# A change to a kernel

A Trainium2 kernel in raw Bass for eight cores. Each change is traced through the code before it is run; then its result is given, and at the end why.

## The inputs

From the reference program:

~~~python
kernel_name = 'mk_seq_postln_d1_jaxref_1024_4cdcf6'
def setup_inputs(seed: int = 0):
    np.random.seed(seed)
    _w = jnp.asarray
    def _L0_attn_setup():
        import jax, jax.numpy as jnp
        import numpy as np
        D_MODEL = 1024
        N_HEADS = 16
        def get_freqs(seq, n_dim):
            inv = 1.0 / 10000.0 ** (jnp.arange(0, n_dim, 2, dtype=jnp.float32) / n_dim)
            pos = jnp.arange(seq, dtype=jnp.float32)
            return pos[:, None] * inv[None, :]
        def rope(x, freq):
            xf = x.astype(jnp.float32)
            x1 = xf[..., 0::2]
            x2 = xf[..., 1::2]
            cos = jnp.cos(freq)[None, :, None, :]
            sin = jnp.sin(freq)[None, :, None, :]
            r1 = x1 * cos - x2 * sin
            r2 = x1 * sin + x2 * cos
            out = jnp.stack([r1, r2], axis=-1).reshape(x.shape)
            return out.astype(x.dtype)
        key = jax.random.key(seed)
        k1, k2, k3, k4, k5 = jax.random.split(key, 5)
        batch, seq = (2, 2048)
        x = jax.random.normal(k1, (batch, seq, D_MODEL), dtype=jnp.float16)
        scale = jnp.float16(0.02)
        qw = jax.random.normal(k2, (D_MODEL, D_MODEL), dtype=jnp.float16) * scale
        kw = jax.random.normal(k3, (D_MODEL, D_MODEL), dtype=jnp.float16) * scale
        vw = jax.random.normal(k4, (D_MODEL, D_MODEL), dtype=jnp.float16) * scale
        ow = jax.random.normal(k5, (D_MODEL, D_MODEL), dtype=jnp.float16) * scale
        return {'x': x, 'qw': qw, 'kw': kw, 'vw': vw, 'ow': ow}
    _L0_attn_in = _L0_attn_setup()
    def _L0_ffn_setup():
        import jax, jax.numpy as jnp
        import numpy as np
        H = 1024
        I = 4096
        E = 4
        LN_EPS = 1e-12
        def _layer_norm(x, gamma, beta, eps=LN_EPS):
            mu = jnp.mean(x, axis=-1, keepdims=True)
            var = jnp.mean(jnp.square(x - mu), axis=-1, keepdims=True)
            return (x - mu) * jax.lax.rsqrt(var + eps) * gamma + beta
        key = jax.random.key(seed)
        ks = jax.random.split(key, 8)
        B, S = (4, 512)
        scale = 0.02
        return {'hidden_states': jax.random.normal(ks[0], (B, S, H), jnp.float32), 'W_router': jax.random.normal(ks[1], (H, E), jnp.float32) * scale, 'W1': jax.random.normal(ks[2], (E, H, I), jnp.float32) * scale, 'b1': jax.random.normal(ks[3], (E, I), jnp.float32) * scale, 'Wo': jax.random.normal(ks[4], (I, H), jnp.float32) * scale, 'bo': jax.random.normal(ks[5], (H,), jnp.float32) * scale, 'ln_gamma': jnp.ones((H,), jnp.float32), 'ln_beta': jnp.zeros((H,), jnp.float32)}
    _L0_ffn_in = _L0_ffn_setup()
    _d = {
        "L0_attn_x": _L0_attn_in["x"],
        "L0_attn_qw": _L0_attn_in["qw"],
        "L0_attn_kw": _L0_attn_in["kw"],
        "L0_attn_vw": _L0_attn_in["vw"],
        "L0_attn_ow": _L0_attn_in["ow"],
        "L0_ffn_W_router": _L0_ffn_in["W_router"],
        "L0_ffn_W1": _L0_ffn_in["W1"],
        "L0_ffn_b1": _L0_ffn_in["b1"],
        "L0_ffn_Wo": _L0_ffn_in["Wo"],
        "L0_ffn_bo": _L0_ffn_in["bo"],
        "L0_ffn_ln_gamma": _L0_ffn_in["ln_gamma"],
        "L0_ffn_ln_beta": _L0_ffn_in["ln_beta"],
    }
    _x0 = _d["L0_attn_x"]
    _d["L0_attn_x"] = jax.random.normal(jax.random.fold_in(jax.random.key(seed), 1), (16, 2048, 1024), dtype=_x0.dtype)
    del _x0
    return _d
~~~

## The kernel

This version passes the check below. Parts that the changes do not touch are left out, as marked.

~~~python
import numpy as np
import concourse.bass as bass
import concourse.mybir as mybir
from concourse.bass_utils import run_bass_kernel_spmd
F32 = mybir.dt.float32
F16 = mybir.dt.float16
I32 = mybir.dt.int32
U8 = mybir.dt.uint8
AF = mybir.ActivationFunctionType
ALU = mybir.AluOpType
AX = mybir.AxisListType
D = 1024
S = 2048
NSEQ = 2
T = NSEQ * S
NT = T // 128
NH = 16
NCH = 8
TG = 512
NTG = S // TG
NP = NH // 2
NGR = NTG * NP
NE = 4
DFF = 4096
NIC = DFF // 128
SCALE = 1.0 / 32.0
MASKVAL = -60000.0
LN_EPS_OUT = 1e-5
LN_EPS_IN = 1e-12
NBIG = 16
NSMALL = 3
NB = NBIG + NSMALL
NST = 2 * NBIG + NSMALL
SLOTS = 128 * NST
CAP = 212832
FREE0 = 3072
# ... lines 37 to 39 left out
    def __init__(self, nc, base, lo, hi):
        self.nc, self.base, self.at, self.hi = nc, base, lo, hi
    def alloc(self, name, shape, dtype):
        per_part = int(np.prod(shape[1:])) * mybir.dt.size(dtype)
        h = self.nc.alloc_sbuf_tensor_at(name, list(shape), dtype, offset=self.base + self.at)
        self.at += (per_part + 31) // 32 * 32
        assert self.at <= self.hi, (name, self.at, self.hi)
        return h
def build():
    nc = bass.Bass("TRN2", target_bir_lowering=False)
    xT_d = nc.dram_tensor("xT", [D, T], F16, kind="ExternalInput").ap()
    xrows_d = nc.dram_tensor("xrows", [T, D], F16, kind="ExternalInput").ap()
    qw_d = nc.dram_tensor("qwq", [4, 128, NCH * 256], F16, kind="ExternalInput").ap()
    kw_d = nc.dram_tensor("kwq", [4, 128, NCH * 256], F16, kind="ExternalInput").ap()
    vw_d = nc.dram_tensor("vwh", [2, 128, NCH * 512], F16, kind="ExternalInput").ap()
    ow_d = nc.dram_tensor("oww", [D, D], F16, kind="ExternalInput").ap()
    wrb_d = nc.dram_tensor("wrb", [128, NE * D], F32, kind="ExternalInput").ap()
    w1_d = nc.dram_tensor("w1r", [NIC, 4, 128, 1024], F32, kind="ExternalInput").ap()
    b1_d = nc.dram_tensor("b1c", [128, 128], F32, kind="ExternalInput").ap()
    wo_d = nc.dram_tensor("wor", [NIC, 128, D], F32, kind="ExternalInput").ap()
    bo_d = nc.dram_tensor("bor", [128, D], F32, kind="ExternalInput").ap()
    gam_d = nc.dram_tensor("gamt", [128, D], F32, kind="ExternalInput").ap()
    bet_d = nc.dram_tensor("bett", [128, D], F32, kind="ExternalInput").ap()
    out_d = nc.dram_tensor("out", [T + SLOTS, D], F32, kind="ExternalOutput").ap()
    x1f_d = nc.dram_tensor("x1f", [T, D], F32, kind="Internal").ap()
    sums_d = nc.dram_tensor("sums", [2, 1024], F32, kind="Internal").ap()
    rec_d = nc.dram_tensor("recs", [2, 1024], F32, kind="Internal").ap()
    gd_d = nc.dram_tensor("gd", [NST, 128, NIC, 2, 128], F16, kind="Internal").ap()
# ... lines 68 to 70 left out
    cc_d = nc.inline_tensor(np.tile(np.cos(freq), (4, 1)).astype(np.float32), "cc_c")
    ss_d = nc.inline_tensor(np.tile(np.sin(freq), (4, 1)).astype(np.float32), "ss_c")
# ... lines 73 to 92 left out
    backing = nc.alloc_sbuf_tensor("backing", [128, CAP], U8)
    base = nc.lookup_mloc(backing).addr
    RP = Region(nc, base, 0, FREE0)
    attc_s = RP.alloc("attc", [128, 640], F16)
    id16_s, id64_s, mskt_s, mskq_s, ones_s = (attc_s[:, 128 * i:128 * i + 128] for i in range(5))
    id32_s = RP.alloc("id32", [128, 128], F32)
# ... lines 99 to 101 left out
    idg_s = RP.alloc("idg", [128, NST], I32)
    ids_s = RP.alloc("ids", [128, NST], I32)
# ... lines 104 to 108 left out
    RA = Region(nc, base, FREE0, E0)
    qT_s = [RA.alloc(f"qT{p}", [128, S], F16) for p in range(NP)]
    kT_s = [RA.alloc(f"kT{p}", [128, S], F16) for p in range(NP)]
    vp_s = RA.alloc("vp", [128, 12 * 1040], F16)
    vf_s = RA.alloc("vf", [128, 4 * 1040], F32)
    RX = Region(nc, base, E0, E1)
    xts_s = [RX.alloc("xts0", [128, NCH * TG], F16)]
    wqk_s = [[RX.alloc(f"w{n}0", [128, NCH * 256], F16) for n in "qk"]]
    wv_s = RX.alloc("wv", [128, NCH * 512], F16)
    rt1_s = RX.alloc("rt1", [128, 2 * TG], F32)
    rt2_s = RX.alloc("rt2", [128, 2 * TG], F32)
    vst_s = [RX.alloc(f"vst{i}", [128, 512], F16) for i in range(2)]
    RX = Region(nc, base, E1, CAP)
# ... lines 122 to 126 left out
    RE = Region(nc, base, E0, E1)
    e32_s = [RE.alloc(f"e32_{i}", [128, 1024], F32) for i in range(3)]
    ef_s = [RE.alloc(f"ef_{i}", [128, 1024], F32) for i in range(2)]
    ehi_s = [RE.alloc(f"ehi_{i}", [128, 1024], F16) for i in range(3)]
    elo_s = [RE.alloc(f"elo_{i}", [128, 1024], F16) for i in range(3)]
    crow_s = [RE.alloc(f"crow{i}", [65, TG], F16) for i in range(3)]
    RE = Region(nc, base, E1, CAP)
    raw_s = [RE.alloc(f"raw{i}", [65, 1024], F32) for i in range(3)]
    bc_s = RE.alloc("bc", [64, 1024], F32)
# ... lines 136 to 142 left out
    RF = Region(nc, base, FREE0, CAP)
# ... lines 144 to 151 left out
    X1 = RF.at
# ... lines 153 to 155 left out
    rows_s = [RF.alloc(f"rows{i}", [128, D], F32) for i in range(2)]
    G0 = RF.at
    gf_s = [RF.alloc(f"gf{i}", [128, 256], F32) for i in range(3)]
    gst_s = [RF.alloc(f"gst{i}", [128, 512], F16) for i in range(3)]
    b1b_s = RF.alloc("b1b", [128, NB * NIC], F32)
    RR = Region(nc, base, XL0, X1)
    wrb_s = RR.alloc("wrbs", [128, NE * D], F32)
    junk_s = [RR.alloc(f"junk{e}", [128, D], F32) for e in range(NE)]
    b1_s = RR.alloc("b1", [128, 128], F32)
    kc_s = RR.alloc("kc", [128, kc_np.shape[1]], F32)
    tri_s = RR.alloc("tri", [128, 256], F16)
    lg_s = RR.alloc("lg", [128, NT * NE], F32)
    ge_s = RR.alloc("ge", [128, NT * NE], F32)
    mx_s = RR.alloc("mx", [128, NT], F32)
    oh_s = RR.alloc("oh", [128, NT * NE], F32)
# ... lines 171 to 184 left out
    rh_s = RR.alloc("rh", [128, NT * 2 * NST], F16)
    idf_s = RR.alloc("idf", [128, 4 * NST], F32)
    b1w_s = RR.alloc("b1w", [128, NB * NIC], F32)
    RX = Region(nc, base, X0, XL0)
    xr_s = [RX.alloc(f"xr{i}", [128, D], F32) for i in range(4)]
    RW = Region(nc, base, X0, X1)
    woh_s = RW.alloc("woh", [128, NIC * D], F16)
    wol_s = RW.alloc("wol", [128, NIC * D], F16)
    y_s = [RW.alloc(f"y{i}", [128, D], F32) for i in range(2)]
# ... lines 194 to 196 left out
    gam_s, bet_s = [nc.alloc_sbuf_tensor_at(n, [128, D], F32,
                                            offset=base + X1 + 32768 + i * 4096)
                    for i, n in enumerate(("gams", "bets"))]
    bo_s = nc.alloc_sbuf_tensor_at("bos", [128, D], F32, offset=base + G0)
    PA = nc.alloc_psum_tensor("PA", [128, 2048], F32)
    PB = nc.alloc_psum_tensor("PB", [128, 1024], F32)
    PC = nc.alloc_psum_tensor("PC", [128, 1024], F32)
    def sem(name):
        return nc.alloc_semaphore(name=f"sem_{name}")
# ... lines 206 to 212 left out
    d_su, d_sl, d_rs, d_bc = sem("d_su"), sem("d_sl"), sem("d_rs"), sem("d_bc")
    d_x1st = [sem(f"d_x1st{i}") for i in range(2)]
    d_rc = sem("d_rc")
    d_xr = [sem(f"d_xr{i}") for i in range(4)]
    d_rows = [sem(f"d_rows{i}") for i in range(2)]
    d_slab = [sem(f"d_slab{i}") for i in range(2)]
    d_gst = [sem(f"d_gst{i}") for i in range(3)]
    d_gt = [[sem(f"d_gt{i}_{q}") for q in range(4)] for i in range(2)]
# ... lines 221 to 233 left out
    lg_v, oh_v, rank_t, bin_v, rh_v, id_t, id_v = (
        sem("lg_v"), sem("oh_v"), sem("rank_t"), sem("bin_v"), sem("rh_v"), sem("id_t"),
        sem("id_v"))
    tr_t, trh_s, trl_v = sem("tr_t"), sem("trh_s"), sem("trl_v")
# ... lines 238 to 240 left out
    xb_p, rb_p = sem("xb_p"), sem("rb_p")
# ... lines 242 to 245 left out
    def group(s, g):
        return s * NGR + g
    def n_units(g):
        return 4 * (g // NP) + 4
    def unit0(s, g):
        qg, p = g // NP, g % NP
        return s * 320 + NP * 2 * qg * (qg + 1) + p * n_units(g)
    def unit_cols(g, kt):
        return max(0, kt - 4 * (g // NP)) * 128
    def split(n):
        return n % 4 != 3
    def splits(n):
        return n + 1 - (n + 1) // 4
    def split_unit(a):
        return a // 3 * 4 + a % 3
    def v_tile(kt):
        k, v = (splits(kt) - 1, vp_s) if split(kt) else (kt // 4, vf_s)
        return v[:, k * 1040:(k + 1) * 1040]
    def both(t):
        return t[:, :].rearrange("p (h c) -> p h c", h=2)
    def chunk(g, i):
        return i - 4 if g % NP == 2 and g > NP and 4 <= i < 8 else None
    TASKS = [(g, k) for g in range(NGR) for k in range(n_units(g))]
    WHEN, LAST_AT = {}, {}
# ... lines 270 to 282 left out
    def ready(g, i, after):
        return [a for a, m in LAST_AT.items() if m == unit0(0, g) + i - after]
    def next_unit(g, i):
        return (g, i + 1) if i + 1 < n_units(g) else (g + 1, 0)
    def units():
        return [(g, i) for g in range(NGR) for i in range(n_units(g))]
    LAG = 3
    def kc(name):
        o, n = KO[name]
        return kc_s[:, o:o + n]
    def bin_tiles(b):
        return [2 * b, 2 * b + 1] if b < NBIG else [NBIG + b]
    def bin_cols(b):
        return (256 * b, 256) if b < NBIG else (256 * NBIG + 128 * (b - NBIG), 128)
    NG = NIC * NB
    def sync_prog(E):
        for dst, srcp in ((attc_s, att_d.ap()), (id32_s, id32_d.ap())):
            E.dma_start(out=dst[:], in_=srcp).then_inc(d_const, 16)
        def xts_load(s, tg):
            c = s * S + tg * TG
            E.dma_start(out=xts_s[tg][:].rearrange("p (d t) -> p d t", d=NCH),
                        in_=xT_d[:, c:c + TG].rearrange("(d p) t -> p d t", p=128)
                        ).then_inc(d_xts[tg], 16)
        def angles(tg):
            for dst, srcp in ((ccs_s, cc_d.ap()), (sss_s, ss_d.ap())):
                E.dma_start(out=dst[:, tg * TG:(tg + 1) * TG],
                            in_=srcp[:, tg * TG:(tg + 1) * TG]).then_inc(d_cs[tg], 16)
        def wqk_load(s, qd):
            if 4 * s + qd >= 2:
                E.wait_ge(proj_t, 32 * s + 8 * (qd - 1))
            for w, src in enumerate((qw_d, kw_d)):
                E.dma_start(out=wqk_s[qd % 2][w][:], in_=src[qd]).then_inc(d_wqk[qd % 2], 16)
        def first_loads(s):
            if s:
                E.wait_ge(pv_t, 320 * s)
            wqk_load(s, 0)
            xts_load(s, 0)
            E.dma_start(out=wv_s[:], in_=vw_d[0]).then_inc(d_wv, 16)
        def x1_out(s, k):
            for t in range(s * 16 + 4 * k, s * 16 + 4 * k + 4):
                E.wait_ge(x1_v, t + 1)
                E.dma_start(out=x1f_d[t * 128:(t + 1) * 128, :],
                            in_=z_s[t % 2][:]).then_inc(d_x1st[t % 2], 16)
        def rotated_out(s, qd, w):
            n = (s * 4 + qd) * 2 + w
            E.wait_ge(rope_v, 4 * (n + 1))
            for j in range(2):
                dst = (qT_s, kT_s)[w][2 * qd + j]
                for hh in range(2):
                    for eo in range(2):
                        r = 64 * j + 32 * hh
                        E.dma_start(out=dst[64 * hh + 32 * eo:64 * hh + 32 * eo + 32, :],
                                    in_=ro_s[w][r:r + 32, eo * S:(eo + 1) * S]
                                    ).then_inc(d_ro[w], 16)
        def sums_out(s, g):
            G = group(s, g)
            E.wait_ge(raw_k, G + 1)
            E.dma_start(out=sums_d[G % 2:G % 2 + 1, :], in_=raw_s[G % 3][64:65, :]).then_inc(d_su, 16)
            E.wait_ge(d_su, 16 * (G + 1))
            if G >= 2:
                E.wait_ge(rc_v, G - 1)
            E.dma_start(out=sm_in[G % 2][:],
                        in_=sums_d[G % 2:G % 2 + 1, :].rearrange("a (p c) -> (a p) c", c=8)
                        ).then_inc(d_sl, 16)
        def recips_back(s, g):
            G = group(s, g)
            E.wait_ge(rc_v, G + 1)
            E.dma_start(out=rec_d[G % 2:G % 2 + 1, :].rearrange("a (p c) -> (a p) c", c=8),
                        in_=sm_rc[G % 2][:]).then_inc(d_rs, 16)
            E.wait_ge(d_rs, 16 * (G + 1))
            if G:
                E.wait_ge(mul_p, G)
            E.dma_start(out=bc_s[:], in_=rec_d[G % 2:G % 2 + 1, :].broadcast_to([64, 1024])
                        ).then_inc(d_bc, 16)
        def residual_rows(s, k, half):
            for tt in (2 * half, 2 * half + 1):
                t = s * 16 + 4 * k + tt
                if t >= 2:
                    E.wait_ge(z_v, t - 1)
                E.dma_start(out=xrow_s[t % 2][:], in_=xrows_d[t * 128:(t + 1) * 128, :]
                            ).then_inc(d_xrow[t % 2], 16)
        for s in range(NSEQ):
            if s == 0:
                first_loads(0)
            else:
# ... lines 368 to 372 left out
                    xts_load(s, tg)
                angles(tg)
            wqk_load(s, 1)
            for qd in range(4):
                if qd in (1, 2):
                    rotated_out(s, qd - 1, 0)
                    rotated_out(s, qd - 1, 1)
                    wqk_load(s, qd + 1)
                if qd == 2:
                    E.wait_ge(vproj_t, 32 * s + 16)
                    E.dma_start(out=wv_s[:], in_=vw_d[1]).then_inc(d_wv, 16)
            for qd in (2, 3):
                rotated_out(s, qd, 0)
                rotated_out(s, qd, 1)
            E.wait_ge(vproj_t, 32 * (s + 1))
# ... lines 388 to 410 left out
        def w1_load(k):
            if k >= 2:
                E.wait_ge(sll_v, 2 * (k - 1))
            E.dma_start(out=stage_s[k % 2][:], in_=w1_d[k // 4, k % 4]).then_inc(d_slab[k % 2], 16)
        w1_load(0)
        w1_load(1)
        for t in range(NT):
            if t >= 4:
                E.wait_ge(lg_v, t - 3)
            E.dma_start(out=xr_s[t % 4][:],
                        in_=x1f_d[t * 128:(t + 1) * 128, :]).then_inc(d_xr[t % 4], 16)
        for k in range(2, NIC * 4):
            w1_load(k)
        def g_joint(q):
            last = (8 * q + 7) * NB + 1
            for i in range(3):
                E.wait_ge(d_gst[i], 16 * ((last - i) // 3 + 1))
            if q < 2:
                E.wait_ge(ff_t, NG if q else (NIC - 1) * NB)
            else:
                E.wait_ge(joint_t, q - 1)
            for st in range(4):
                E.dma_start(out=gt_s[q % 2][:, st * 2048:(st + 1) * 2048],
                            in_=gd_d[st, :, 8 * q:8 * q + 8].rearrange("p a h c -> p (a h c)")
                            ).then_inc(d_gt[q % 2][st], 16)
        def g_load(st):
# ... lines 437 to 442 left out
            else:
                E.wait_ge(y_t, max(4, st - 1))
            for q in range(4):
                E.dma_start(out=gt_s[st % 2][:, q * 2048:(q + 1) * 2048],
# ... lines 447 to 459 left out
        for st in range(4, NST):
            g_load(st)
    def pool_prog(E):
        def lows(s, g, kt):
            n = unit0(s, g) + kt
            if split(n):
                a = splits(n) - 1
                c0 = unit_cols(g, kt)
                E.wait_ge(exp_s, n + 1)
                E.wait_ge(hi_s, a + 1)
                if a >= 3:
                    E.wait_ge(pv_t, split_unit(a - 3) + 1)
                E.tensor_tensor(both(elo_s[a % 3])[:, :, c0:512], both(e32_s[a % 3])[:, :, c0:512],
                                both(ehi_s[a % 3])[:, :, c0:512], ALU.subtract).then_inc(lo_p, 1)
        def normalize(s, g, step):
            G, p = group(s, g), g % NP
            raw = raw_s[G % 3]
            if step == 0:
                E.wait_ge(d_bc, 16 * (G + 1))
                if G:
                    E.wait_ge(atl_p, G)
                E.tensor_tensor(t32_s[0:64, :], raw[0:64, 0:512], bc_s[:, 0:512], ALU.mult)
            elif step == 1:
                E.drain()
                E.tensor_tensor(t32_s[64:128, :], raw[0:64, 512:1024], bc_s[:, 512:1024],
                                ALU.mult).then_inc(mul_p, 1)
                E.wait_ge(mul_p, G + 1)
            elif step == 2:
                if g >= NP:
                    E.wait_ge(ow_t, s * 16 + 4 * (g // NP))
                E.tensor_copy(athi_s[p][:], t32_s[:]).then_inc(ath_p, 1)
            else:
                E.wait_ge(ath_p, G + 1)
                E.tensor_tensor(atlo_s[p][:], t32_s[:], athi_s[p][:],
                                ALU.subtract).then_inc(atl_p, 1)
        for s in range(NSEQ):
            E.wait_ge(vproj_t, 32 * (s + 1))
# ... lines 497 to 505 left out
                            normalize(s, a, step)
        def row_gather(st):
            E.indirect_dma_start(
                rows_s[st % 2][:], None, x1f_d[:, :],
                IndirectOffsetOnAxis(idg_s[:, st:st + 1], 0)).then_inc(d_rows[st % 2], 16)
        def bin_gather(b):
            for st in bin_tiles(b):
                if st >= 2:
                    E.wait_ge(tr_t, st - 1)
                row_gather(st)
        def g_store(ic, b):
            G = ic * NB + b
            t0, n = bin_tiles(b)[0], len(bin_tiles(b))
            E.wait_ge(gl_v, G + 1)
            E.dma_start(out=gd_d[t0:t0 + n, :, ic].rearrange("t p h c -> p t (h c)"),
                        in_=gst_s[G % 3][:, 0:256 * n].rearrange("p (t x) -> p t x", t=n)
                        ).then_inc(d_gst[G % 3], 16)
        E.wait_ge(id_v, 1)
        for i in range(2):
            E.wait_ge(d_x1st[i], 16 * 8 * NSEQ)
        bin_gather(0)
        bin_gather(1)
        for ic in range(NIC):
            for b in range(NB):
                if ic == 0 and b + 2 < NB:
                    bin_gather(b + 2)
                g_store(ic, b)
        for i in range(3):
            E.wait_ge(d_gst[i], 16 * ((NG - 1 - i) // 3 + 1))
        E.dma_start(out=bo_s[:], in_=bo_d).then_inc(d_bo, 16)
        E.wait_ge(ff_t, NG)
        E.wait_ge(d_tail, 32)
        E.wait_ge(d_bo, 16)
        def out_scatter(st):
            E.wait_ge(out_v, st + 1)
            E.indirect_dma_start(
                out_d[:, :], IndirectOffsetOnAxis(ids_s[:, st:st + 1], 0),
                y_s[st % 2][:], None).then_inc(d_out[st % 2], 16)
        for st in range(NST):
            if st >= 2:
                E.wait_ge(ty_v, st - 1)
            else:
                E.wait_ge(trl_v, NST)
            row_gather(st)
            E.wait_ge(d_rows[st % 2], 16 * ((NST - st % 2 + 1) // 2 + st // 2 + 1))
            if st >= 2:
                E.wait_ge(d_out[st % 2], 16 * (st // 2))
            E.tensor_tensor(y_s[st % 2][:], rows_s[st % 2][:], bo_s[:], ALU.add).then_inc(xb_p, 1)
            E.wait_ge(xb_p, st + 1)
            E.tensor_tensor(rows_s[st % 2][:], rows_s[st % 2][:], bet_s[:],
                            ALU.add).then_inc(rb_p, 1)
            if st:
                out_scatter(st - 1)
        out_scatter(NST - 1)
        for i in range(2):
            E.wait_ge(d_out[i], 16 * ((NST - i + 1) // 2))
    def tensor_prog(E):
        E.wait_ge(d_const, 16 * 2)
        def qk_task(s, qd, w, tg):
            u = s * 32 + qd * 8 + w * 4 + tg
            ps = PA[:, (u % 2) * 1024:(u % 2) * 1024 + 1024]
            if w == 0 and tg == 0:
                E.wait_ge(d_wqk[qd % 2], 32 * (2 * s + qd // 2 + 1))
            if qd == 0 and w == 0:
                E.wait_ge(d_xts[tg], 16 * (s + 1))
            if u >= 2:
                E.wait_ge(rope_rd, u - 1)
# ... lines 573 to 610 left out
        def shift_rows(s, g):
            G = group(s, g)
            E.wait_ge(negc_v, G + 1)
            if G:
                E.wait_ge(crow_k, 2 * G)
            for h in range(2):
                for j in range(4):
                    mm = E.matmul(PB[96:97, 512 * h + 128 * j:512 * h + 128 * j + 128],
                                  negc_s[:, 4 * h + j:4 * h + j + 1], id16_s,
                                  start=True, stop=True)
            mm.then_inc(crow_t, 1)
# ... lines 622 to 668 left out
        def values_back(s, g, i):
            while i < LAG and g > 0:
                g, i = g - 1, i + n_units(g - 1)
            if i >= LAG:
                values(s, g, i - LAG)
        def output_part(tt, ps, pairs):
            for c in pairs:
                for lo in range(2):
                    at = (atlo_s if lo else athi_s)[c][:, tt * 128:(tt + 1) * 128]
                    for jg in range(2):
                        mm = E.matmul(ps[:, jg * 512:(jg + 1) * 512], at,
                                      ow_s[:, c * D + jg * 512:c * D + (jg + 1) * 512],
                                      start=(c == 0 and lo == 0), stop=(c == NP - 1 and lo == 1))
            return mm
        def output_chunk(s, k, tt):
            t = s * 16 + 4 * k + tt
            if tt == 0:
                E.wait_ge(atl_p, group(s, NP * k) + NP)
                E.wait_ge(d_ow, 16 * (s + 1))
                E.wait_ge(mx_v, max(unit0(s, a) + b + 1 for a, b in WHEN[NP * k + 10, 3]))
            else:
                E.wait_ge(z_v, t)
            output_part(tt, PC, range(NP)).then_inc(ow_t, 1)
# ... lines 692 to 746 left out
        for t in range(NT):
            mm = E.matmul(PB[:, 0:2 * NST], ohl_s[:, t * 128:(t + 1) * 128],
                          rh_s[:, t * 2 * NST:(t + 1) * 2 * NST],
                          start=(t == 0), stop=(t == NT - 1))
        mm.then_inc(id_t, 1)
        E.wait_ge(id_v, 1)
        def bin_transposes(b):
            for st in bin_tiles(b):
                PX = (PB, PC)[st % 2]
                E.wait_ge(d_rows[st % 2], 16 * (st // 2 + 1))
                if st >= 2:
                    E.wait_ge(trl_v, st - 1)
                for c in range(NCH):
                    mm = E.transpose(PX[:, c * 128:(c + 1) * 128],
                                     rows_s[st % 2][:, c * 128:(c + 1) * 128], id32_s[:])
                mm.then_inc(tr_t, 1)
        held = []
        for b in range(NB):
            r = E.alloc_register(name=f"bin{b}")
            E.reg_load(r, bexp_s[0:1, b:b + 1])
            held.append(r)
        bin_transposes(0)
        for ic in range(NIC):
            ip = ic % 2
            E.wait_ge(slh_s, (ic + 1) * NCH)
            E.wait_ge(sll_v, (ic + 1) * NCH)
            for b in range(NB):
                G = ic * NB + b
# ... lines 775 to 803 left out
        def second(ps, g, ic):
            gh, gl = g[:, 0:128], g[:, 128:256]
            for j in (0, 512):
                E.matmul(ps[:, j:j + 512], gh, woh_s[:, ic * D + j:ic * D + j + 512],
                         start=(ic == 0), stop=False)
            for j in (0, 512):
                E.matmul(ps[:, j:j + 512], gh, wol_s[:, ic * D + j:ic * D + j + 512],
                         start=False, stop=False)
            for j in (0, 512):
                mm = E.matmul(ps[:, j:j + 512], gl, woh_s[:, ic * D + j:ic * D + j + 512],
                              start=False, stop=(ic == NIC - 1))
            return mm
        for ic in range(NIC):
# ... lines 817 to 827 left out
        for st in range(4, NST):
# ... lines 829 to 834 left out
    def scalar_prog(E):
# ... lines 836 to 858 left out
        def result_out(s, g):
            G = group(s, g)
            E.wait_ge(pv_t, unit0(s, g) + n_units(g))
            if G >= 3:
                E.wait_ge(mul_p, G - 2)
            E.activation(raw_s[G % 3][:], PB[0:65, :], AF.Copy).then_inc(raw_k, 1)
        def shift_out(s, g):
            G = group(s, g)
            E.wait_ge(crow_t, G + 1)
            for h in range(2):
                E.activation(crow_s[G % 3][64 * h:64 * h + 1, :],
                             PB[96:97, 512 * h:512 * h + 512], AF.Copy).then_inc(crow_k, 1)
        def layer_norm(s, k, tt):
            t = s * 16 + k * 4 + tt
            E.wait_ge(z_v, t + 1)
            E.activation(sq16a_s[:], z_s[t % 2][:], AF.Square, accum_out=vec_s[:, 10:11])
            E.mul(vec_s[:, 1:2], vec_s[:, 8:9], 1.0 / D)
            E.drain()
            E.square(vec_s[:, 2:3], vec_s[:, 1:2]).then_inc(ms_s, 1)
            E.wait_ge(var_v, t + 1)
            E.activation(vec_s[:, 4:5], vec_s[:, 3:4], AF.Sqrt, bias=eps5_s[:]).then_inc(rt_s, 1)
# ... lines 880 to 913 left out
        def w1_high(ic):
            if ic >= 2:
                E.wait_ge(ff_t, (ic - 1) * NB)
            for dc in range(NCH):
                k = ic * 4 + dc // 2
                E.wait_ge(d_slab[k % 2], 16 * (k // 2 + 1))
                E.activation(w1t_s[ic % 2][2 * dc][:],
                             stage_s[k % 2][:, dc % 2 * 512:dc % 2 * 512 + 512],
                             AF.Copy).then_inc(slh_s, 1)
        def high_rows(b):
            for st in bin_tiles(b):
                PX = (PB, PC)[st % 2]
                E.wait_ge(tr_t, st + 1)
                E.activation(xh_all[:, :, st * 128:(st + 1) * 128],
                             PX[:, :].rearrange("p (d c) -> p d c", c=128),
                             AF.Copy).then_inc(trh_s, 1)
        E.wait_ge(d_rc, 64)
        w1_high(0)
        E.wait_ge(lg_v, NT)
        high_rows(0)
        for ic in range(NIC):
            if ic + 1 < NIC and ic:
                w1_high(ic + 1)
            for b in range(NB):
                if ic == 0 and b + 1 < NB:
                    high_rows(b + 1)
                G = ic * NB + b
# ... lines 941 to 945 left out
                if G == 0:
                    E.wait_ge(bin_v, 1)
                E.activation(gf_s[G % 3][:, 0:n], PA[:, (G % 4) * 512:(G % 4) * 512 + n], AF.Gelu,
                             bias=b1b_s[:, b * NIC + ic:b * NIC + ic + 1]).then_inc(gel_s, 1)
# ... lines 950 to 960 left out
        for st in range(NST):
# ... lines 962 to 978 left out
    def route(E):
        def te(t):
            return t[:].rearrange("p (t e) -> p t e", e=NE)
        def per_e(ap):
            return ap.unsqueeze(1).broadcast_to([128, NT, NE])
        small = [sm_s[:, 4 * i:4 * i + 4] for i in range(40)]
        (n4, f4, r4, key, rank, top, fcum, fst, bpos, c4, q4, qcum, qst, u4, d4, f256, a256,
         delta) = small[:18]
        one = sm_s[:, 200:208]
        E.wait_ge(d_rc, 64)
        for t in range(NT):
            E.wait_ge(d_xr[t % 4], 16 * (t // 4 + 1))
            for e in range(NE):
                r = E.scalar_tensor_tensor(junk_s[e][:], xr_s[t % 4][:], 1.0,
                                           wrb_s[:, e * D:(e + 1) * D], ALU.mult, ALU.mult,
                                           accum_out=lg_s[:, t * NE + e:t * NE + e + 1])
            r.then_inc(lg_v, 1)
            E.drain()
        E.tensor_reduce(mx_s[:], te(lg_s), AX.X, ALU.max)
# ... lines 998 to 1091 left out
        E.tensor_tensor(rh4[:, :, 0, :], eq3,
                        kc("tile").unsqueeze(2).broadcast_to([128, NT, NST]), ALU.mult)
        E.tensor_scalar(rh4[:, :, 1, :], eq3, kc("p1"), None, ALU.mult).then_inc(rh_v, 1)
        be = be_s[:].rearrange("p (b e) -> p b e", e=NE)
        bw = bw_s[:].rearrange("p (b e) -> p b e", e=NE)
        def edges(lo, hi, first, last, got, wrk):
            n = hi - lo
            num = kc("bins")[:, lo:hi].unsqueeze(2).broadcast_to([128, n, NE])
            E.tensor_tensor(got[:, lo:hi], num, first.unsqueeze(1).broadcast_to([128, n, NE]),
                            ALU.is_ge)
            E.tensor_tensor(wrk[:, lo:hi], num, last.unsqueeze(1).broadcast_to([128, n, NE]),
                            ALU.is_lt)
            E.drain()
            E.tensor_tensor(got[:, lo:hi], got[:, lo:hi], wrk[:, lo:hi], ALU.mult)
            E.drain()
# ... lines 1107 to 1123 left out
        for e in range(NE):
# ... lines 1125 to 1128 left out
            if e:
                E.tensor_tensor(b1b_s[:], b1b_s[:], b1w_s[:], ALU.add)
                E.drain()
        E.drain().then_inc(bin_v, 1)
        v, w, a = idf_s[:, 0:NST], idf_s[:, NST:2 * NST], idf_s[:, 2 * NST:3 * NST]
        E.wait_ge(id_t, 1)
        E.tensor_copy(a, PB[:, NST:2 * NST])
        E.drain()
        E.scalar_tensor_tensor(v, PB[:, 0:NST], 128.0, a, ALU.mult, ALU.add)
        E.drain()
        E.scalar_tensor_tensor(w, v, 0.0, kc("past"), ALU.is_equal, ALU.mult)
        E.tensor_scalar(a, v, 1.0, 0.0, ALU.subtract, ALU.max)
        E.drain()
        E.scalar_tensor_tensor(v, v, -1.0, w, ALU.add, ALU.add)
        E.tensor_copy(idg_s[:], a)
        E.drain()
        E.tensor_copy(ids_s[:], v)
        E.drain().then_inc(id_v, 1)
    def vector_prog(E):
        E.memset(eps5_s[:], LN_EPS_OUT)
        E.memset(eps12_s[:], LN_EPS_IN).then_inc(k_eps, 1)
        E.wait_ge(d_const, 16 * 2)
        def rotate(s, qd, w, tg):
            u = s * 32 + qd * 8 + w * 4 + tg
            ps = both(PA[:, (u % 2) * 1024:(u % 2) * 1024 + 1024])
            cols = slice(tg * TG, (tg + 1) * TG)
            if qd == 0 and w == 0:
                E.wait_ge(d_cs[tg], 32 * (s + 1))
            E.wait_ge(proj_t, u + 1)
            E.tensor_tensor(both(rt1_s), ps, ccs_s[:, cols].unsqueeze(1).broadcast_to([128, 2, TG]),
                            ALU.mult)
            E.tensor_tensor(both(rt2_s), ps, sss_s[:, cols].unsqueeze(1).broadcast_to([128, 2, TG]),
                            ALU.mult).then_inc(rope_rd, 1)
            E.drain()
            n = (s * 4 + qd) * 2 + w
            if tg == 0 and s * 4 + qd:
                E.wait_ge(d_ro[w], 16 * 8 * (s * 4 + qd))
            E.tensor_tensor(ro_s[w][:, cols], rt1_s[:, 0:TG], rt2_s[:, TG:2 * TG], ALU.subtract)
            E.tensor_tensor(ro_s[w][:, S + tg * TG:S + (tg + 1) * TG], rt1_s[:, TG:2 * TG],
                            rt2_s[:, 0:TG], ALU.add).then_inc(rope_v, 1)
            E.drain()
        def max_part(s, g, k):
            qg = g // NP
            j, ch = k // (qg + 1), k % (qg + 1)
            w = 512 if ch < qg else 128 * (j + 1)
            n = unit0(s, g) + k
            E.wait_ge(mx_t, n + 1)
            E.tensor_reduce(mxc_s[g % 2][:].rearrange("p (h j c) -> p h j c", h=2, j=4)[:, :, j, ch],
                            both(PC)[:, :, 0:w], AX.X, ALU.max).then_inc(mx_v, 1)
        def max_all(s, g):
            G = group(s, g)
            E.drain()
            if G:
                E.wait_ge(crow_t, G)
            E.tensor_reduce(negc_s[:].rearrange("p (h j) -> p h j", h=2),
                            mxc_s[g % 2][:].rearrange("p (h j c) -> p h j c", h=2, j=4)[:, :, :, 0:g // NP + 1],
                            AX.X, ALU.max, negate=True).then_inc(negc_v, 1)
            E.drain()
        def reciprocals(s, g):
            G = group(s, g)
            E.wait_ge(d_sl, 16 * (G + 1))
            if G >= 2:
                E.wait_ge(d_rs, 16 * (G - 1))
            E.reciprocal(sm_rc[G % 2][:], sm_in[G % 2][:]).then_inc(rc_v, 1)
        def residual(s, k, tt, ps):
            t = s * 16 + k * 4 + tt
            z = z_s[t % 2]
            E.wait_ge(ow_t, t + 1)
            E.wait_ge(d_xrow[t % 2], 16 * (t // 2 + 1))
            if t >= 2:
                E.wait_ge(d_x1st[t % 2], 16 * (t // 2))
            E.scalar_tensor_tensor(z[:], ps, 1.0, xrow_s[t % 2][:], ALU.mult, ALU.add,
                                   accum_out=vec_s[:, 8:9]).then_inc(z_v, 1)
        def norm(s, k, tt):
            t = s * 16 + k * 4 + tt
            z = z_s[t % 2]
            E.wait_ge(ms_s, t + 1)
            E.scalar_tensor_tensor(vec_s[:, 3:4], vec_s[:, 10:11], 1.0 / D, vec_s[:, 2:3],
                                   ALU.mult, ALU.subtract).then_inc(var_v, 1)
            E.drain()
            E.wait_ge(rt_s, t + 1)
            E.reciprocal(vec_s[:, 5:6], vec_s[:, 4:5])
            E.drain()
            E.tensor_scalar(z[:], z[:], vec_s[:, 1:2], vec_s[:, 5:6], ALU.subtract,
                            ALU.mult).then_inc(x1_v, 1)
        for s in range(NSEQ):
            for qd in range(4):
                for w in range(2):
                    for tg in range(NTG):
                        rotate(s, qd, w, tg)
            E.wait_ge(vev_s, 32 * (s + 1))
            E.wait_ge(vf_k, 8 * (s + 1))
            E.memset(vp_s[:, :].rearrange("p (t c) -> p t c", c=1040)[:, :, 64::65], 1.0)
            E.memset(vf_s[:, :].rearrange("p (t c) -> p t c", c=1040)[:, :, 64::65],
# ... lines 1223 to 1248 left out
        def w1_low(ic):
            if ic >= 2:
                E.wait_ge(ff_t, (ic - 1) * NB)
            for dc in range(NCH):
                E.wait_ge(slh_s, ic * NCH + dc + 1)
                E.tensor_tensor(w1t_s[ic % 2][2 * dc + 1][:],
                                stage_s[(ic * 4 + dc // 2) % 2][:, dc % 2 * 512:dc % 2 * 512 + 512],
                                w1t_s[ic % 2][2 * dc][:], ALU.subtract).then_inc(sll_v, 1)
        def low_rows(b):
            for st in bin_tiles(b):
                PX = (PB, PC)[st % 2]
                E.wait_ge(trh_s, st + 1)
                E.tensor_tensor(xl_all[:, :, st * 128:(st + 1) * 128],
                                PX[:, :].rearrange("p (d c) -> p d c", c=128),
                                xh_all[:, :, st * 128:(st + 1) * 128],
                                ALU.subtract).then_inc(trl_v, 1)
        w1_low(0)
        low_rows(0)
        for ic in range(NIC):
            if ic + 1 < NIC and ic:
                w1_low(ic + 1)
            for b in range(NB):
                if ic == 0 and b + 1 < NB:
                    low_rows(b + 1)
                G = ic * NB + b
# ... lines 1274 to 1276 left out
                E.tensor_tensor(g2[:, :, 1],
                                gf_s[G % 3][:, 0:n].rearrange("p (t c) -> p t c", c=128),
                                g2[:, :, 0], ALU.subtract).then_inc(gl_v, 1)
                if ic == 0 and b == 3:
                    w1_low(1)
        E.wait_ge(ff_t, NG)
        for k in range(NIC):
            E.wait_ge(woh_k, k + 1)
            E.tensor_tensor(wol_s[:, k * D:(k + 1) * D], stage_s[k % 2][:],
                            woh_s[:, k * D:(k + 1) * D], ALU.subtract).then_inc(wol_k, 1)
        E.wait_ge(d_tail, 32)
        bank = (PA[:, 0:1024], PA[:, 1024:2048], PB[:, :], PC[:, :])
        for st in range(NST):
            y, r = y_s[st % 2], rows_s[st % 2]
            E.wait_ge(y_t, st + 1)
            E.wait_ge(xb_p, st + 1)
            E.scalar_tensor_tensor(y[:], bank[st % 4], 1.0, y[:], ALU.mult, ALU.add,
                                   accum_out=vec_s[:, 12:13]).then_inc(tz_v, 1)
            E.wait_ge(tms_s, st + 1)
            E.scalar_tensor_tensor(vec_s[:, 3:4], vec_s[:, 13:14], 1.0 / D, vec_s[:, 2:3],
                                   ALU.mult, ALU.subtract).then_inc(tvar_v, 1)
            E.scalar_tensor_tensor(y[:], y[:], vec_s[:, 1:2], gam_s[:], ALU.subtract, ALU.mult)
            E.drain()
# ... lines 1300 to 1303 left out
            E.scalar_tensor_tensor(y[:], y[:], vec_s[:, 5:6], r[:], ALU.mult, ALU.add,
                                   accum_out=vec_s[:, 14:15]).then_inc(ty_v, 1)
            E.wait_ge(oms_s, st + 1)
            E.scalar_tensor_tensor(vec_s[:, 3:4], vec_s[:, 15:16], 1.0 / D, vec_s[:, 2:3],
                                   ALU.mult, ALU.subtract).then_inc(ovar_v, 1)
            E.drain()
            E.wait_ge(ort_s, st + 1)
# ... lines 1311 to 1316 left out
        def _(eng):
            sync_prog(eng)
        @block.gpsimd
        def _(eng):
            pool_prog(eng)
        @block.tensor
        def _(eng):
            tensor_prog(eng)
        @block.scalar
        def _(eng):
            scalar_prog(eng)
        @block.vector
        def _(eng):
            vector_prog(eng)
# ... lines 1331 to 1345 left out
    for qd in range(4):
# ... lines 1347 to 1352 left out
    def by_columns(w, n):
        return np.ascontiguousarray(
            w.reshape(NCH, 128, D // n, n).transpose(2, 1, 0, 3).reshape(D // n, 128, NCH * n))
# ... lines 1356 to 1380 left out
def kernel(**inputs):
    in_maps = _stage_inputs(inputs)
    nc = build()
    res = run_bass_kernel_spmd(nc, in_maps, core_ids=list(range(8)))
    out = np.concatenate([np.asarray(r["out"])[:T] for r in res.results], axis=0)
    return out.reshape(16, 2048, 1024).astype(np.float32)
~~~

## The check

Each version is built for the chip and then run in the instruction-level simulator with its race detector on. The run must end, and the outputs must be finite and agree with the reference within bounds. A version can fail by a data race, a semaphore race, a deadlock, NaN or inf, wrong values, a read of memory that it has not written, or a refusal by the build. The simulator fills memory that was never written with NaN and refuses most reads of bytes that still belong to an earlier tile.

## Change 1, to the kernel above

~~~diff
--- before.py
+++ after.py
@@ -109,9 +109,14 @@
     RA = Region(nc, base, FREE0, E0)
     qT_s = [RA.alloc(f"qT{p}", [128, S], F16) for p in range(NP)]
     kT_s = [RA.alloc(f"kT{p}", [128, S], F16) for p in range(NP)]
+    wrl_s, lj_s, lx_s = ([nc.alloc_sbuf_tensor_at(f"{n}{i}", [128, w * D], F32,
+                                                  offset=base + FREE0 + 4096 * o)
+                          for i, o in enumerate(at)]
+                         for n, w, at in (("wrl", 2, (6, 14)), ("lj", 1, (12, 13)), ("lx", 1, (4, 5))))
     vp_s = RA.alloc("vp", [128, 12 * 1040], F16)
     vf_s = RA.alloc("vf", [128, 4 * 1040], F32)
     RX = Region(nc, base, E0, E1)
+    RW0 = RX
     xts_s = [RX.alloc("xts0", [128, NCH * TG], F16)]
     wqk_s = [[RX.alloc(f"w{n}0", [128, NCH * 256], F16) for n in "qk"]]
     wv_s = RX.alloc("wv", [128, NCH * 512], F16)
@@ -129,7 +134,11 @@
     ef_s = [RE.alloc(f"ef_{i}", [128, 1024], F32) for i in range(2)]
     ehi_s = [RE.alloc(f"ehi_{i}", [128, 1024], F16) for i in range(3)]
     elo_s = [RE.alloc(f"elo_{i}", [128, 1024], F16) for i in range(3)]
-    crow_s = [RE.alloc(f"crow{i}", [65, TG], F16) for i in range(3)]
+    crow_s = [RE.alloc(f"crow{i}", [65, TG], F16) for i in range(2)]
+    RE.at = max(RE.at, RW0.at)
+    lg_s = RE.alloc("lg", [128, NT * NE], F32)
+    LG0 = RE.at - 4 * NT * NE
+    crow_s += [RE.alloc("crow2", [65, TG], F16)]
     RE = Region(nc, base, E1, CAP)
     raw_s = [RE.alloc(f"raw{i}", [65, 1024], F32) for i in range(3)]
     bc_s = RE.alloc("bc", [64, 1024], F32)
@@ -158,13 +167,13 @@
     gf_s = [RF.alloc(f"gf{i}", [128, 256], F32) for i in range(3)]
     gst_s = [RF.alloc(f"gst{i}", [128, 512], F16) for i in range(3)]
     b1b_s = RF.alloc("b1b", [128, NB * NIC], F32)
+    rows_s += [RF.alloc(f"rows{i}", [128, D], F32) for i in range(2, 4)]
     RR = Region(nc, base, XL0, X1)
     wrb_s = RR.alloc("wrbs", [128, NE * D], F32)
     junk_s = [RR.alloc(f"junk{e}", [128, D], F32) for e in range(NE)]
     b1_s = RR.alloc("b1", [128, 128], F32)
     kc_s = RR.alloc("kc", [128, kc_np.shape[1]], F32)
     tri_s = RR.alloc("tri", [128, 256], F16)
-    lg_s = RR.alloc("lg", [128, NT * NE], F32)
     ge_s = RR.alloc("ge", [128, NT * NE], F32)
     mx_s = RR.alloc("mx", [128, NT], F32)
     oh_s = RR.alloc("oh", [128, NT * NE], F32)
@@ -185,6 +194,7 @@
     rh_s = RR.alloc("rh", [128, NT * 2 * NST], F16)
     idf_s = RR.alloc("idf", [128, 4 * NST], F32)
     b1w_s = RR.alloc("b1w", [128, NB * NIC], F32)
+    assert RR.at <= LG0 and LG0 + NT * NE * 4 <= X1
     RX = Region(nc, base, X0, XL0)
     xr_s = [RX.alloc(f"xr{i}", [128, D], F32) for i in range(4)]
     RW = Region(nc, base, X0, X1)
@@ -213,8 +223,10 @@
     d_su, d_sl, d_rs, d_bc = sem("d_su"), sem("d_sl"), sem("d_rs"), sem("d_bc")
     d_x1st = [sem(f"d_x1st{i}") for i in range(2)]
     d_rc = sem("d_rc")
+    d_wl = sem("d_wl")
+    d_lx = [sem(f"d_lx{i}") for i in range(2)]
     d_xr = [sem(f"d_xr{i}") for i in range(4)]
-    d_rows = [sem(f"d_rows{i}") for i in range(2)]
+    d_rows = [sem(f"d_rows{i}") for i in range(4)]
     d_slab = [sem(f"d_slab{i}") for i in range(2)]
     d_gst = [sem(f"d_gst{i}") for i in range(3)]
     d_gt = [[sem(f"d_gt{i}_{q}") for q in range(4)] for i in range(2)]
@@ -287,6 +299,8 @@
     def units():
         return [(g, i) for g in range(NGR) for i in range(n_units(g))]
     LAG = 3
+    EARLY = 12
+    REST = range(EARLY, NT)
     def kc(name):
         o, n = KO[name]
         return kc_s[:, o:o + n]
@@ -361,6 +375,11 @@
                     E.wait_ge(z_v, t - 1)
                 E.dma_start(out=xrow_s[t % 2][:], in_=xrows_d[t * 128:(t + 1) * 128, :]
                             ).then_inc(d_xrow[t % 2], 16)
+        def logit_rows(t):
+            if t >= 2:
+                E.wait_ge(lg_v, t - 1)
+            E.dma_start(out=lx_s[t % 2][:], in_=x1f_d[t * 128:(t + 1) * 128, :]
+                        ).then_inc(d_lx[t % 2], 16)
         for s in range(NSEQ):
             if s == 0:
                 first_loads(0)
@@ -373,6 +392,11 @@
                     xts_load(s, tg)
                 angles(tg)
             wqk_load(s, 1)
+            if s:
+                for h in range(2):
+                    E.dma_start(out=wrl_s[h][:], in_=wrb_d[:, h * 2 * D:h * 2 * D + 2 * D]).then_inc(d_wl, 16)
+                for t in range(2):
+                    logit_rows(t)
             for qd in range(4):
                 if qd in (1, 2):
                     rotated_out(s, qd - 1, 0)
@@ -381,6 +405,11 @@
                 if qd == 2:
                     E.wait_ge(vproj_t, 32 * s + 16)
                     E.dma_start(out=wv_s[:], in_=vw_d[1]).then_inc(d_wv, 16)
+                if s and qd < 3:
+                    for t in range(4 * qd + 2, min(4 * qd + 6, EARLY)):
+                        logit_rows(t)
+            if s:
+                E.wait_ge(lg_v, EARLY)
             for qd in (2, 3):
                 rotated_out(s, qd, 0)
                 rotated_out(s, qd, 1)
@@ -414,8 +443,8 @@
             E.dma_start(out=stage_s[k % 2][:], in_=w1_d[k // 4, k % 4]).then_inc(d_slab[k % 2], 16)
         w1_load(0)
         w1_load(1)
-        for t in range(NT):
-            if t >= 4:
+        for t in REST:
+            if t >= EARLY + 4:
                 E.wait_ge(lg_v, t - 3)
             E.dma_start(out=xr_s[t % 4][:],
                         in_=x1f_d[t * 128:(t + 1) * 128, :]).then_inc(d_xr[t % 4], 16)
@@ -506,12 +535,12 @@
                             normalize(s, a, step)
         def row_gather(st):
             E.indirect_dma_start(
-                rows_s[st % 2][:], None, x1f_d[:, :],
-                IndirectOffsetOnAxis(idg_s[:, st:st + 1], 0)).then_inc(d_rows[st % 2], 16)
+                rows_s[st % 4][:], None, x1f_d[:, :],
+                IndirectOffsetOnAxis(idg_s[:, st:st + 1], 0)).then_inc(d_rows[st % 4], 16)
         def bin_gather(b):
             for st in bin_tiles(b):
-                if st >= 2:
-                    E.wait_ge(tr_t, st - 1)
+                if st >= 4:
+                    E.wait_ge(tr_t, st - 3)
                 row_gather(st)
         def g_store(ic, b):
             G = ic * NB + b
@@ -523,12 +552,12 @@
         E.wait_ge(id_v, 1)
         for i in range(2):
             E.wait_ge(d_x1st[i], 16 * 8 * NSEQ)
-        bin_gather(0)
-        bin_gather(1)
+        for b in range(3):
+            bin_gather(b)
         for ic in range(NIC):
             for b in range(NB):
-                if ic == 0 and b + 2 < NB:
-                    bin_gather(b + 2)
+                if ic == 0 and b + 3 < NB:
+                    bin_gather(b + 3)
                 g_store(ic, b)
         for i in range(3):
             E.wait_ge(d_gst[i], 16 * ((NG - 1 - i) // 3 + 1))
@@ -547,12 +576,12 @@
             else:
                 E.wait_ge(trl_v, NST)
             row_gather(st)
-            E.wait_ge(d_rows[st % 2], 16 * ((NST - st % 2 + 1) // 2 + st // 2 + 1))
+            E.wait_ge(d_rows[st % 4], 16 * ((NST - st % 4 + 3) // 4 + st // 4 + 1))
             if st >= 2:
                 E.wait_ge(d_out[st % 2], 16 * (st // 2))
-            E.tensor_tensor(y_s[st % 2][:], rows_s[st % 2][:], bo_s[:], ALU.add).then_inc(xb_p, 1)
+            E.tensor_tensor(y_s[st % 2][:], rows_s[st % 4][:], bo_s[:], ALU.add).then_inc(xb_p, 1)
             E.wait_ge(xb_p, st + 1)
-            E.tensor_tensor(rows_s[st % 2][:], rows_s[st % 2][:], bet_s[:],
+            E.tensor_tensor(rows_s[st % 4][:], rows_s[st % 4][:], bet_s[:],
                             ALU.add).then_inc(rb_p, 1)
             if st:
                 out_scatter(st - 1)
@@ -753,19 +782,20 @@
         def bin_transposes(b):
             for st in bin_tiles(b):
                 PX = (PB, PC)[st % 2]
-                E.wait_ge(d_rows[st % 2], 16 * (st // 2 + 1))
+                E.wait_ge(d_rows[st % 4], 16 * (st // 4 + 1))
                 if st >= 2:
                     E.wait_ge(trl_v, st - 1)
                 for c in range(NCH):
                     mm = E.transpose(PX[:, c * 128:(c + 1) * 128],
-                                     rows_s[st % 2][:, c * 128:(c + 1) * 128], id32_s[:])
+                                     rows_s[st % 4][:, c * 128:(c + 1) * 128], id32_s[:])
                 mm.then_inc(tr_t, 1)
+        bin_transposes(0)
+        E.wait_ge(bin_v, 1)
         held = []
         for b in range(NB):
             r = E.alloc_register(name=f"bin{b}")
             E.reg_load(r, bexp_s[0:1, b:b + 1])
             held.append(r)
-        bin_transposes(0)
         for ic in range(NIC):
             ip = ic % 2
             E.wait_ge(slh_s, (ic + 1) * NCH)
@@ -986,8 +1016,8 @@
          delta) = small[:18]
         one = sm_s[:, 200:208]
         E.wait_ge(d_rc, 64)
-        for t in range(NT):
-            E.wait_ge(d_xr[t % 4], 16 * (t // 4 + 1))
+        for t in REST:
+            E.wait_ge(d_xr[t % 4], 16 * ((t - EARLY) // 4 + 1))
             for e in range(NE):
                 r = E.scalar_tensor_tensor(junk_s[e][:], xr_s[t % 4][:], 1.0,
                                            wrb_s[:, e * D:(e + 1) * D], ALU.mult, ALU.mult,
@@ -1092,6 +1122,20 @@
         E.tensor_tensor(rh4[:, :, 0, :], eq3,
                         kc("tile").unsqueeze(2).broadcast_to([128, NT, NST]), ALU.mult)
         E.tensor_scalar(rh4[:, :, 1, :], eq3, kc("p1"), None, ALU.mult).then_inc(rh_v, 1)
+        v, w, a = idf_s[:, 0:NST], idf_s[:, NST:2 * NST], idf_s[:, 2 * NST:3 * NST]
+        E.wait_ge(id_t, 1)
+        E.tensor_copy(a, PB[:, NST:2 * NST])
+        E.drain()
+        E.scalar_tensor_tensor(v, PB[:, 0:NST], 128.0, a, ALU.mult, ALU.add)
+        E.drain()
+        E.scalar_tensor_tensor(w, v, 0.0, kc("past"), ALU.is_equal, ALU.mult)
+        E.tensor_scalar(a, v, 1.0, 0.0, ALU.subtract, ALU.max)
+        E.drain()
+        E.scalar_tensor_tensor(v, v, -1.0, w, ALU.add, ALU.add)
+        E.tensor_copy(idg_s[:], a)
+        E.drain()
+        E.tensor_copy(ids_s[:], v)
+        E.drain().then_inc(id_v, 1)
         be = be_s[:].rearrange("p (b e) -> p b e", e=NE)
         bw = bw_s[:].rearrange("p (b e) -> p b e", e=NE)
         def edges(lo, hi, first, last, got, wrk):
@@ -1130,20 +1174,6 @@
                 E.tensor_tensor(b1b_s[:], b1b_s[:], b1w_s[:], ALU.add)
                 E.drain()
         E.drain().then_inc(bin_v, 1)
-        v, w, a = idf_s[:, 0:NST], idf_s[:, NST:2 * NST], idf_s[:, 2 * NST:3 * NST]
-        E.wait_ge(id_t, 1)
-        E.tensor_copy(a, PB[:, NST:2 * NST])
-        E.drain()
-        E.scalar_tensor_tensor(v, PB[:, 0:NST], 128.0, a, ALU.mult, ALU.add)
-        E.drain()
-        E.scalar_tensor_tensor(w, v, 0.0, kc("past"), ALU.is_equal, ALU.mult)
-        E.tensor_scalar(a, v, 1.0, 0.0, ALU.subtract, ALU.max)
-        E.drain()
-        E.scalar_tensor_tensor(v, v, -1.0, w, ALU.add, ALU.add)
-        E.tensor_copy(idg_s[:], a)
-        E.drain()
-        E.tensor_copy(ids_s[:], v)
-        E.drain().then_inc(id_v, 1)
     def vector_prog(E):
         E.memset(eps5_s[:], LN_EPS_OUT)
         E.memset(eps12_s[:], LN_EPS_IN).then_inc(k_eps, 1)
@@ -1211,11 +1241,28 @@
             E.drain()
             E.tensor_scalar(z[:], z[:], vec_s[:, 1:2], vec_s[:, 5:6], ALU.subtract,
                             ALU.mult).then_inc(x1_v, 1)
+        def logit(t, e):
+            if t == 0 and e == 0:
+                E.wait_ge(d_wl, 32)
+            if e == 0:
+                E.wait_ge(d_lx[t % 2], 16 * (t // 2 + 1))
+            r = E.scalar_tensor_tensor(lj_s[e % 2][:], lx_s[t % 2][:], 1.0,
+                                       wrl_s[e // 2][:, e % 2 * D:e % 2 * D + D],
+                                       ALU.mult, ALU.mult,
+                                       accum_out=lg_s[:, t * NE + e:t * NE + e + 1])
+            if e == NE - 1:
+                r.then_inc(lg_v, 1)
+            if e % 2:
+                E.drain()
         for s in range(NSEQ):
             for qd in range(4):
                 for w in range(2):
                     for tg in range(NTG):
                         rotate(s, qd, w, tg)
+                        u = qd * 8 + w * 4 + tg
+                        if s and u < 2 * EARLY:
+                            for e in (0, 1):
+                                logit(u // 2, u % 2 * 2 + e)
             E.wait_ge(vev_s, 32 * (s + 1))
             E.wait_ge(vf_k, 8 * (s + 1))
             E.memset(vp_s[:, :].rearrange("p (t c) -> p t c", c=1040)[:, :, 64::65], 1.0)
@@ -1287,7 +1334,7 @@
         E.wait_ge(d_tail, 32)
         bank = (PA[:, 0:1024], PA[:, 1024:2048], PB[:, :], PC[:, :])
         for st in range(NST):
-            y, r = y_s[st % 2], rows_s[st % 2]
+            y, r = y_s[st % 2], rows_s[st % 4]
             E.wait_ge(y_t, st + 1)
             E.wait_ge(xb_p, st + 1)
             E.scalar_tensor_tensor(y[:], bank[st % 4], 1.0, y[:], ALU.mult, ALU.add,
~~~

### Trace

1. Hunks in order.
- `wrl_s`, `lj_s`, `lx_s`: raw aliases in 4096-byte blocks from FREE0. `RW0` keeps the first RX region.
- `crow_s[2]` moves. `lg_s` leaves RR for [E0,E1), with `LG0` and a new assert.
- `rows_s` goes from 2 to 4 slots. New semaphores are `d_wl` and `d_lx[2]`, and `d_rows` becomes four.
- `EARLY = 12` rows get their logits during the s=1 projection: sync gets `logit_rows`, vector gets `logit`. `REST` is 12..31.
- The gathers, transposes and tail use `st % 4`.
- `bin_transposes(0)` moves before the register loads, with `wait_ge(bin_v, 1)` between.
- In `route`, the `id_v` block moves before the bin edges.

2. Alias blocks. Each qT and kT is 2048*2 = 4096 bytes, so blocks 0-7 are qT0-7 and 8-15 are kT0-7. `lx` is on qT4 and qT5, `wrl0` (8192 bytes) on qT6-7, `lj` on kT4 and kT5, `wrl1` on kT6-7. `rotated_out(s, qd, w)` writes tiles 2qd and 2qd+1, so qd 0 and 1 touch only tiles 0-3. The writes of tiles 4-7 come after `E.wait_ge(lg_v, EARLY)`. Could sequence 0 still be reading those tiles? `first_loads(1)` waits `pv_t` 320, which is every values unit of sequence 0. The Trainium skill says MATMULs complete in program order, so earlier score matmuls are done. The vector's `lj` writes follow `d_lx`, issued by sync after that wait.

3. Is row t of `x1f_d` landed when `logit_rows(t)` reads it? Both DMAs are on sync, and the Trainium skill's DMA page says a queue does not order a read behind a write. `logit_rows` has no `d_x1st` wait of its own. `residual` for t waits `d_x1st[t % 2]` at 16*(t//2): t=12 requires even rows 0..10, t=13 odd rows 1..11. So z_v = 14 proves rows 0..11 landed, which is exactly EARLY = 12. `residual_rows` for t=15 waits `z_v` 14 on sync, and `x1_out(0,3)` waits `x1_v` up to 16. Their call sites are in left-out lines (388-410). The reloading of the E1 region needs chunk 3 of sequence 0 finished, so the order is consistent with what is printed.

4. Vector and sync at s=1. The vector does rotate u, then two logits; row t completes after u = 2t+1. Sync loads rows 0 and 1, then 2..5 (lg_v 1..4; 4 is reached at u=7), then `rotated_out(1,0,*)`. Rotate u=8 waits for that `d_ro`; sync needs only lg_v 4 and rope_v 36, both done at u=7. Middle: rows 6..9 wait lg_v up to 8, reached at u=15, and then `rotated_out(1,1,*)` feeds u=16. Last: `vproj_t` 48, then rows 10 and 11 (lg_v 9, 10; u=19), then lg_v 12 at u=23, then `rotated_out(1,2,*)` for u=24. Could vproj 48 need a later u? The vector stops at u=20 after `rope_rd` is raised, leaving tensor free through u=22. The interleave with `v_task` is left out; 16 of 32 v tasks against 23 of 32 qk tasks leaves room. No cycle appears.

5. Slot reuse. `lx_s[t%2]` is reloaded after lg_v ≥ t-1, meaning row t-2 is finished. `lj_s[0]` is rewritten by e=2 after the drain following e=1. `d_lx[i]` has one load in flight at a time. `d_wl` 32 is two loads, both wanted.

6. lg_v totals: 12 + 20 = 32 = NT, matching scalar's `wait_ge(lg_v, NT)`. REST: slots 12%4 = 0, count (t-12)//4+1; t=16 waits lg_v 13, i.e. row 12 done; t=31 waits 28, row 27 done. The arithmetic agrees.

7. Does `lg_s` survive attention? RX to `vst1`: 8192+8192+8192+4096+4096+2048 = 34816. RE through two crows: 12288+8192+12288+2048 = 34816. So lg is at E0+34816, beyond both phases, and crow2 follows, ending at E0+36352. E0 = 3072+65536+24960+16640 = 110208, so LG0 = 145024. RR stays below LG0 by the assert and lg ends at 145536 ≤ X1, so no RR buffer or later RF buffer above X1 covers it. xl_all apparently covers it, but `low_rows` runs on vector after `route`. E1 is left out; growth is 512 bytes, and the whole sum cannot be formed.

8. rows2 and rows3 add 8192 bytes in RF. If X0 is FREE0, two 71680-byte x arrays give X1 = 146432. Taking 40960 for the unseen w1t and stage, then rows 8192, gf 3072, gst 3072, b1b 2432 and the new 8192 gives 212352, under 212832. The first part is inferred, not printed. `G0` precedes the addition, so `bo_s` does not move.

9. Gather ring. st=4 waits tr_t 1, which is st 0 transposed; st=5 waits 2. `bin_transposes(0)` supplies both before any register load. At pool b=0, bin 3 waits tr_t 3 and 4, the same values the earlier bin_gather(2) asked for, so the chain with `g_store` gains no new dependency. Late: b=15 gathers st 34 with tr_t 31. Tensor counts: st 34 waits d_rows[2] 16*9.

10. Tail counts. First-pass uses per slot: (35-i+3)//4 = 9, 9, 9, 8, which matches st 0..32, 1..33, 2..34, 3..31. The tail adds st//4+1. A tail gather at st ≥ 2 waits ty_v st-1, so the slot's former holder st-4 is done; st 0 waits trl_v 35. Vector takes `rows_s[st % 4]` as pool does.

11. Moved id block. PB is read after `id_t`, and tensor waits `id_v` before transposing into PB. The bin part now overlaps with gathers and with `high_rows(0)` into xh_all. Does tensor read `bexp_s` too early? `E.wait_ge(bin_v, 1)` closes that. Scalar waits bin_v at G == 0 before b1b. The xr slots under xh_all are free at lg_v 32. RR scratch sits away from xh_all and rows. The unseen bin lines formerly ran beside the id matmul in PB, so they cannot depend on PB; the printed ones use SBUF only.

12. New operands: VectorE reads SBUF fp32 pairs at partition 0, and wrl, lx and lg each have a writer before the first read. No fault was found. The riskiest new access is the `x1f_d` read in `logit_rows`, closed by residual's `d_x1st` waits seen through z_v, with EARLY at the 12 rows thus covered. The remaining doubt is the unseen call order and the space limits. The forecast is a pass.

Verdict before the run: it passes the check (chance of passing: 77 in 100).

### Result

The version passed the check. It also gave the right result on a Trainium2 chip.

## Why change 1 passed

A near version read memory that it had not written, or went out of bounds:

~~~text
RuntimeError: Attempt to read data for sbuf tensor bexp_50 (id: 14) accessed memory that's uninitialized
~~~

From that version to this one:

~~~diff
--- before.py
+++ after.py
@@ -790,4 +790,6 @@
                                      rows_s[st % 4][:, c * 128:(c + 1) * 128], id32_s[:])
                 mm.then_inc(tr_t, 1)
+        bin_transposes(0)
+        E.wait_ge(bin_v, 1)
         held = []
         for b in range(NB):
@@ -795,5 +797,4 @@
             E.reg_load(r, bexp_s[0:1, b:b + 1])
             held.append(r)
-        bin_transposes(0)
         for ic in range(NIC):
             ip = ic % 2
~~~

The easiest place to break was the tensor engine's read of `bexp_s`. In the kernel before the change, tensor ran `E.wait_ge(id_v, 1)` before the loads, and `route` raised `id_v` only after `E.drain().then_inc(bin_v, 1)`. So `id_v` also proved that the bin tables were finished.

The change moves the `id_v` block ahead of the bin edges. `id_v` now proves that `idg_s` and `ids_s` are written. It says nothing about `bexp_s`, whose writer is in left-out lines but must finish before tensor reads it.

The near version lacked the bin wait. Its message names the sbuf tensor `bexp_50` and an uninitialized read. The message names no instruction, but `E.reg_load(r, bexp_s[0:1, b:b + 1])` is the only printed read of that buffer, and the lines that differ only put the transposes and the wait on `bin_v` ahead of it.

This version moves `bin_transposes(0)` ahead of the loads and adds `E.wait_ge(bin_v, 1)` between them. The wait is what closes the read. The transposes need no bin table, and placing them first lets them run while vector still builds the tables. The deciding rule comes from the code: when a signal is raised earlier, every reader that relied on what used to precede it needs another order behind that work, such as a wait of its own. The near version on a chip: not run.

The trace in hindsight. The forecast was right. Step 11 decided it: it asked whether tensor reads `bexp_s` too early and closed that with `E.wait_ge(bin_v, 1)`. Step 12 ranked the `x1f_d` read in `logit_rows` as riskiest, while the near run failed at `bexp_s`.

Step 2 rested on a call of `first_loads(1)` that is not printed, step 3 on left-out call sites for `x1_out` and `residual_rows`, step 4 on `v_task`, step 7 on an E0 inferred from the allocations, and step 8 on sizes not printed. The build and run settle the space doubts of steps 7 and 8 and show that the order in steps 3 and 4 neither hung nor raced in the simulator. The chip run separately gave the right result.

To carry over. When a block that raises a semaphore is moved ahead of other work on its engine, list every wait on that semaphore, and check that each buffer read behind it is still written before the increment or has a wait of its own.
